# A change to a kernel

A Trainium2 kernel in raw Bass. Each change is traced through the code before it is run; then its result is given, and at the end why.

## The inputs

From the reference program:

~~~python
kernel_name = 'mk_cond_seq_d1_seqx_r4_0b3fc7'
_drawn_inputs = setup_inputs
def setup_inputs(seed: int=0):
    np.random.seed(seed)
    _w = jnp.asarray
    def _rec_inputs():
        import jax
        import jax.numpy as jnp
        _rk = jax.random.key(seed)
        x = -0.0003929 + 0.9999 * jax.random.normal(jax.random.fold_in(_rk, 1), (128, 64, 256), jnp.float32)
        _lenS = 64 - jax.random.randint(jax.random.fold_in(_rk, 7), (128,), 0, max(1, 64 // 4) + 1, jnp.int32)
        _lenS2 = 64 - jax.random.randint(jax.random.fold_in(_rk, 8), (128,), 0, max(1, 64 // 4) + 1, jnp.int32)
        cond_256 = -0.0209273 + 1.04763 * jax.random.normal(jax.random.fold_in(_rk, 11), (128, 64), jnp.float32)
        return (x, cond_256)
    x, cond_256 = _rec_inputs()
    def _L0_cond_setup():
        import jax, jax.numpy as jnp
        import numpy as np
        EPS = 1e-06
        def act_quant(x):
            scale = 127.0 / jnp.clip(jnp.max(jnp.abs(x), axis=-1, keepdims=True), 1e-05, None)
            return jnp.clip(jnp.round(x * scale), -128.0, 127.0) / scale
        def weight_quant(w):
            scale = 1.0 / jnp.clip(jnp.mean(jnp.abs(w)), 1e-05, None)
            return jnp.clip(jnp.round(w * scale), -1.0, 1.0) / scale
        key = jax.random.key(seed)
        k0, k1, k2, k3, k4 = jax.random.split(key, 5)
        B, S, D, FF, C = (4, 1024, 256, 1024, 64)
        return {'x': jax.random.normal(k0, (B, S, D), jnp.float32), 'cond': jax.random.normal(k1, (B, C), jnp.float32), 'norm_w': jax.random.normal(k2, (D, C), jnp.float32) * 0.02, 'up_w': jax.random.normal(k3, (2 * FF, D), jnp.float32) * 0.02, 'down_w': jax.random.normal(k4, (D, FF), jnp.float32) * 0.02}
    _L0_cond_all = _L0_cond_setup()
    _L0_cond_in = {k: v for k, v in _L0_cond_all.items() if k in ('norm_w', 'up_w', 'down_w')}
    del _L0_cond_all
    return {'x': x, 'cond_256': cond_256, 'L0_cond_norm_w': _L0_cond_in['norm_w'], 'L0_cond_up_w': _L0_cond_in['up_w'], 'L0_cond_down_w': _L0_cond_in['down_w']}
def setup_inputs(seed=0):
    import zlib
    import numpy as np
    out = dict(_drawn_inputs(seed))
    spreads = {}
    factors = {'cond_256': 8.0, 'L0_cond_norm_w': 8.0}
    for name, (base, spread) in spreads.items():
        noise = np.random.default_rng([zlib.crc32(name.encode()), seed]).standard_normal(out[name].shape)
        drawn = base * np.exp(spread * noise) if base else spread * noise
        out[name] = jnp.asarray(drawn.astype(out[name].dtype))
    for name, factor in factors.items():
        out[name] = (out[name] * factor).astype(out[name].dtype)
    return out
~~~

## The kernel

This version passes the check below. Parts that the changes do not touch are left out, as marked.

~~~python
import concourse.bass as bass
from concourse import mybir
from contextlib import ExitStack
def cond_bitlinear_ffn(nc: bass.Bass, x, cond_norm, up_wT, down_wT, out):
    fp32, fp16, bf16 = mybir.dt.float32, mybir.dt.float16, mybir.dt.bfloat16
    int16, int32 = mybir.dt.int16, mybir.dt.int32
    ALU, ACT, AX = mybir.AluOpType, mybir.ActivationFunctionType, mybir.AxisListType
    P = 128
    B, S, D = x.shape
    C = cond_norm.shape[0]
    FF = down_wT.shape[0]
    KD = D // P
    NF = FF // P
    NG = 4
    TOK = NG * P
    NT = B * S // TOK
    G = NT * NG
    BT = TOK // S
    SP_B = P // BT
    CW = 512
    NJ = FF // CW
    VAL, GATE = 0, 1
    AHEAD = 2
    F32G = 2
    XS, HS, QS, US, HA = 6, 3, 6, 3, 4
    DEQ, YS, LATE = 16, 4, 5
    W0, W1 = 8, 60
    NP = (W1 - W0) // 2
    NB = KD * 2
    EPS = 1e-6
    QMIN = 1e-5
    TINY = 1e-30
    TOP, H_ROOM = 2.0 ** 10, 2.0 ** -2
    EXP_BITS = 0x7F800000
    x_tiles = x.rearrange("b s d -> (b s) d").rearrange("(t p n) d -> t p (n d)", p=P, n=NG)
    out_tiles = out.rearrange("b s d -> (b s) d").rearrange("(t p n) d -> t p (n d)", p=P, n=NG)
    def quantised(g):
        return max(0, min(G, g - (2 if g < 20 else 1 if g < W1 + 2 else 0)))
    def downed(g):
        behind = 5 if g < 10 else 4 if g < 24 else 3 if g < G else 0
        return max(0, min(G, g - behind))
    def paired(g):
        return W0 <= g < W1
    def hcount(g):
        return g + 1 - F32G if g < W0 else W0 - F32G + g - W1 + 1
    def hgroup(i):
        return i + F32G if i < W0 - F32G else W1 + i - (W0 - F32G)
    def last_unit(place):
        return NJ * W0 - 1 - (NJ * W0 - 1 - place) % US
    def vals(g, j):
        if g < W0:
            return NJ * g + j + 1
        if g < W1:
            return NJ * W0 + g - W0 + 1
        return NJ * W0 + W1 - W0 + NJ * (g - W1) + j + 1
    def hs(g, j):
        if g < W0:
            return NJ * g + j + 1
        if g < W1:
            return NJ * W0 + 3 * ((g - W0) // 2) + (3 if j else 1 + (g - W0) % 2)
        return NJ * W0 + 3 * NP + NJ * (g - W1) + j + 1
    scale_dram = nc.dram_tensor("scale_dram", [B, D], fp32).ap()
    ctx = ExitStack()
    with ctx:
        def sb(name, shape, dt):
            return ctx.enter_context(nc.sbuf_tensor(name, shape, dt))
        def pb(name, shape, dt=fp32):
            return ctx.enter_context(nc.psum_tensor(name, shape, dt))
        def sem(name):
            return ctx.enter_context(nc.semaphore(name))
        ident = sb("ident", [P, P], fp32)
        ident_bf = sb("ident_bf", [P, P], bf16)
        ones = sb("ones", [P, P], fp32)
        half_neg = sb("half_neg", [P, NG], fp32)
        eps = sb("eps", [P, NG], fp32)
        table = sb("table", [P, 1], fp32)
        cn_sb = sb("cn_sb", [C, B + D], fp32)
        cond_sb, norm_sb = cn_sb[:, 0:B], cn_sb[:, B:B + D]
        scaleT = sb("scaleT", [P, KD, BT], fp32)
        hT32 = sb("hT32", [P, F32G, KD, P], fp32)
        cond_rep = sb("cond_rep", [C, BT, SP_B], fp32)
        scale_nat = sb("scale_nat", [P, D], fp32)
        scale_tok = sb("scale_tok", [P, 2, D], fp32)
        maxima = sb("maxima", [P, 1 + 2 * NJ], fp32)
        chunk_max = sb("chunk_max", [P, 2], fp32)
        top = sb("top", [4, NJ], fp32)
        top_low = sb("top_low", [4, NJ], fp32)
        top_pow = sb("top_pow", [4, NJ], fp32)
        top_diag = sb("top_diag", [4, NJ, 4], fp32)
        power = sb("power", [P, 1 + 2 * NJ], fp32)
        recip = sb("recip", [P, 1 + 2 * NJ], fp32)
        comp = sb("comp", [P, NJ, 2], fp32)
        w_in = sb("w_in", [P, NJ, 2, KD, CW], fp32)
        w_hi = sb("w_hi", [P, NJ, 2, KD, CW], fp16)
        w_lo = sb("w_lo", [P, NJ, 2, KD, CW], fp16)
        wt_raw = w_in[:, 0, :, :, :].rearrange("p s k c -> p (s k) c")
        wt_full = w_in[:, 1, :, :, :].rearrange("p s k c -> p (s k) c")
        dw = sb("dw", [P, NF, D], fp32)
        dw_abs = sb("dw_abs", [P, NF, D], bf16)
        dw_int = sb("dw_int", [P, NF, D], int16)
        dw_q = sb("dw_q", [P, NF, D], bf16)
        dsum = sb("dsum", [P, 1], fp32)
        dmean = sb("dmean", [P, 1], fp32)
        drec = sb("drec", [P, 1], fp32)
        dmean127 = sb("dmean127", [P, 1], fp32)
        x_sb = sb("x_sb", [P, XS, NG, D], fp32)
        squares_out = sb("squares_out", [P, 2, NG, D], bf16)
        msq = sb("msq", [P, 2, NG], fp32)
        msq_eps = sb("msq_eps", [P, 2, NG], fp32)
        rms = sb("rms", [P, 2, NG], fp32)
        rms_s = sb("rms_s", [P, 2, NG], fp32)
        h = sb("h", [P, 2, D], fp32)
        h_hl = sb("h_hl", [P, 2, 2, D], fp16)
        hp = sb("hp", [P, 2, 2, NB, P], fp32)
        hp_hl = sb("hp_hl", [P, 2, 2, 2, NB, P], fp16)
        hpT = sb("hpT", [P, 2, 2, 2, NB, P], fp16)
        wt_hi = sb("wt_hi", [P, 4, CW], fp16)
        wt_lo = sb("wt_lo", [P, 4, CW], fp16)
        u_two = sb("u_two", [P, CW], fp32)
        u_three = sb("u_three", [P, CW], fp32)
        val_one = sb("val_one", [P, CW], fp32)
        val_two = sb("val_two", [P, CW], fp32)
        hT = sb("hT", [P, HS, 2, KD, P], fp16)
        gel = sb("gel", [P, US + 1, CW], fp32)
        act_h = sb("act_h", [P, HA, NJ, CW], fp32)
        tmax = sb("tmax", [P, 2], fp32)
        tmax_last = sb("tmax_last", [P, 4], fp32)
        tclip = sb("tclip", [P, 2], fp32)
        trec = sb("trec", [P, 2], fp32)
        trec127 = sb("trec127", [P, 2], fp32)
        deq = sb("deq", [P, DEQ], fp32)
        q_int = sb("q_int", [P, 2, FF], int16)
        q_bf = sb("q_bf", [P, 2, FF], bf16)
        qT = sb("qT", [P, QS, NF, P], bf16)
        y_sc = sb("y_sc", [P, YS, D], fp32)
        y_out = sb("y_out", [P, 2, NG, D], fp32)
        ps_gate = [pb(f"ps_gate{i}", [P, CW]) for i in range(US)]
        ps_val = [pb(f"ps_val{i}", [P, CW]) for i in range(US)]
        ps_y = [pb(f"ps_y{i}", [P, CW]) for i in range(2)]
        ps_chainU, ps_one, ps_two = ps_gate[2], ps_gate[1], ps_val[2]
        ps_awake, ps_scaleT, ps_rep = ps_gate[2], ps_val[2], ps_val[2]
        ps_xT, ps_nat, ps_chain = ps_y[0], ps_y[1], ps_y[1]
        cond_loaded = sem("cond_loaded")
        w_loaded = [[sem(f"w_loaded{j}{s}") for s in range(2)] for j in range(NJ)]
        dw_loaded = sem("dw_loaded")
        x_first = [sem(f"x_first{i}") for i in range(F32G)]
        x_loaded = [sem(f"x_loaded{i}") for i in range(XS)]
        scale_stored = sem("scale_stored")
        scale_loaded = [sem(f"scale_loaded{i}") for i in range(2)]
        hT_loaded = [sem(f"hT_loaded{i}") for i in range(HS)]
# ... lines 151 to 223 left out
        def _(sp):
            def load_w(j, s):
                sp.dma_start(w_in[:, j, s, :, :], up_wT[:, j, s, :, :]).then_inc(w_loaded[j][s], 16)
            def load_x(t):
                if t >= XS:
                    sp.wait_ge(y_summed, NG * (t - XS + 1))
                sp.dma_start(x_sb[:, t % XS, :, :].rearrange("p n d -> p (n d)"), x_tiles[t, :, :])\
                    .then_inc(x_loaded[t % XS], 16)
            def load_scale(t):
                if t == 1:
                    sp.wait_ge(scale_stored, 16)
                if t >= 2:
                    last = NG * (t - 1) - 1
                    if paired(last):
                        sp.wait_ge(pair_mul, last - W0 + 1)
                    else:
                        sp.wait_ge(hmul_ready, hcount(last))
                rows = scale_dram[BT * t:BT * (t + 1), :].unsqueeze(1).broadcast_to([BT, SP_B, D])
                sp.dma_start(scale_tok[:, t % 2, :], rows).then_inc(scale_loaded[t % 2], 16)
            def turn_h(g):
                i = hcount(g) - 1
                sp.wait_ge(lo_ready, hcount(g))
                if i >= HS:
                    sp.wait_ge(val_ready, vals(hgroup(i - HS), NJ - 1))
                sp.dma_start_transpose(out=hT[:, i % HS, :, :, :].rearrange("p s k t -> p (s k) t"),
                                       in_=h_hl[:, g % 2, :, :].rearrange("p s d -> p (s d)"))\
                    .then_inc(hT_loaded[i % HS], 16)
            def turn_pair(i, part):
                sp.wait_ge(pair_lo, 2 * i + part + 1)
                if i >= 2:
                    sp.wait_ge(two_ready, 2 * (i - 1))
                sp.dma_start_transpose(out=hpT[:, i % 2, part, :, :, :].rearrange("p s b t -> p (s b) t"),
                                       in_=hp_hl[:, i % 2, part, :, :, :].rearrange("p s b t -> p (s b t)"))\
                    .then_inc((own_loaded, sums_loaded)[part][i % 2], 16)
            def turn_q(g):
                sp.wait_ge(q_ready, g + 1)
                if g >= QS:
                    sp.wait_ge(y_ready, g - QS + 1)
                sp.dma_start_transpose(out=qT[:, g % QS, :, :], in_=q_bf[:, g % 2, :])\
                    .then_inc(qT_loaded[g % QS], 16)
            def store(t):
                sp.wait_ge(y_summed, NG * (t + 1))
                sp.dma_start(out_tiles[t, :, :], y_out[:, t % 2, :, :].rearrange("p n d -> p (n d)"))\
                    .then_inc(y_stored[t % 2], 16)
# ... lines 268 to 282 left out
            def loads(g):
                t, n = g // NG, g % NG
                if n == (0 if paired(g) else 2) and t + 2 < NT:
                    load_scale(t + 2)
                if g in (4, 6, 9):
                    load_x({4: 3, 6: 4, 9: 5}[g])
                done, before = downed(g - 2) // NG, downed(g - 3) // NG
                for i in range(before, min(done, NT - 1)):
                    store(i)
                    if i + XS < NT:
                        load_x(i + XS)
            def turn_quantised(g):
                for i in range(quantised(g - 1), min(quantised(g), G - 1)):
                    turn_q(i)
            for g in range(F32G, W0):
                if g + AHEAD < W0:
                    turn_h(g + AHEAD)
                elif g + 1 == W0:
                    turn_pair(0, 0)
                    turn_pair(0, 1)
# ... lines 303 to 314 left out
                loads(g)
                turn_quantised(g)
                loads(g + 1)
            turn_quantised(W1 - 1)
            for g in range(W1, G + 2):
                if g + AHEAD < G:
                    turn_h(g + AHEAD)
                turn_quantised(g)
                loads(g)
            for n in range(NG):
                if n < NG - 1:
                    sp.wait_ge(y_summed, NG * (NT - 1) + n + 1)
                else:
                    sp.wait_ge(last_y, 1)
                sp.dma_start(out_tiles[NT - 1, :, n * D:(n + 1) * D], y_out[:, (NT - 1) % 2, n, :])\
                    .then_inc(y_stored[(NT - 1) % 2], 16)
            sp.wait_ge(y_stored[0], 16 * (NT // 2))
            sp.wait_ge(y_stored[1], 16 * (NT // 2 - 1 + NG))
        @block.gpsimd
        def _(pool):
            def rms_of(t, lo=0, hi=NG):
                i = t + 1 if t or lo else 0
                pool.wait_ge(msq_ready, i + 1)
                nc.gpsimd.tensor_tensor(msq_eps[:, t % 2, lo:hi], msq[:, t % 2, lo:hi], eps[:, lo:hi], ALU.add)\
                    .then_inc(rms_step, 1)
                pool.wait_ge(rms_step, i + 1)
                if t >= 2:
                    pool.wait_ge(rms_s_ready, t - 1)
                if t == 2:
                    pool.wait_ge(h_ready, NJ * F32G)
                nc.gpsimd.tensor_tensor(rms[:, t % 2, lo:hi], msq_eps[:, t % 2, lo:hi], half_neg[:, lo:hi], ALU.pow)\
                    .then_inc(rms_ready, 1)
            def low_part(g):
                pool.wait_ge(hi_ready, hcount(g))
                nc.gpsimd.tensor_tensor(h_hl[:, g % 2, 1, :], h[:, g % 2, :], h_hl[:, g % 2, 0, :], ALU.subtract)\
                    .then_inc(lo_ready, 1)
            def pair_sums(i):
                pool.wait_ge(pair_mul, 2 * i + 2)
                if i >= 2:
                    pool.wait_ge(pair_lo, 2 * (i - 1))
                own, sums = hp[:, i % 2, 0, :, :], hp[:, i % 2, 1, :, :]
                nc.gpsimd.tensor_tensor(sums[:, 0, :], own[:, 2, :], own[:, 3, :], ALU.add).then_inc(pair_sum, 1)
                nc.gpsimd.tensor_tensor(sums[:, 2, :], own[:, 0, :], own[:, 2, :], ALU.subtract).then_inc(pair_sum, 1)
                pool.wait_ge(pair_sum, 4 * i + 1)
                nc.gpsimd.tensor_tensor(sums[:, 1, :], sums[:, 0, :], own[:, 0, :], ALU.subtract).then_inc(pair_sum, 1)
                pool.wait_ge(pair_sum, 4 * i + 3)
                nc.gpsimd.tensor_tensor(sums[:, 3, :], own[:, 1, :], sums[:, 1, :], ALU.subtract).then_inc(pair_sum, 1)
            def pair_low(i, part):
                pool.wait_ge(pair_hi, 2 * i + part + 1)
                nc.gpsimd.tensor_tensor(hp_hl[:, i % 2, part, 1, :, :], hp[:, i % 2, part, :, :],
                                        hp_hl[:, i % 2, part, 0, :, :], ALU.subtract).then_inc(pair_lo, 1)
            def pair_second(i):
                g = W0 + 2 * i + 1
                pool.wait_ge(val_added, 2 * i + 1)
                pool.wait_ge(gelu_ready, NJ * (g + 1))
                pool.wait_ge(qint_ready, g - HA + 1)
                nc.gpsimd.tensor_tensor(act_h[:, g % HA, 1, :], val_two[:, :], gel[:, US, :], ALU.mult)\
                    .then_inc(pair_h, 1)
            def weight_sum(n):
                if n == 0:
                    pool.wait_ge(wlo_ready, 2)
                    pool.wait_ge(whi_ready, 2)
                    pool.wait_ge(val_ready, NJ * F32G)
                    pool.wait_ge(w_loaded[1][GATE], 16)
                    pool.wait_ge(w_loaded[1][VAL], 16)
                if n % 2 == 1:
                    pool.wait_ge(wt_sum, n)
                left, right = ((w_in[:, 1, VAL, 0, :], w_in[:, 1, GATE, 0, :]), (w_in[:, 1, VAL, 1, :], wt_raw[:, 0, :]),
                               (w_in[:, 1, VAL, 1, :], w_in[:, 1, VAL, 0, :]), (w_in[:, 1, GATE, 1, :], wt_raw[:, 1, :]))[n]
                nc.gpsimd.tensor_tensor(wt_raw[:, n, :], left, right, ALU.subtract).then_inc(wt_sum, 1)
            def weight_sum_low(n):
                pool.wait_ge(wt_scaled, n + 1)
                nc.gpsimd.tensor_tensor(wt_lo[:, n, :], wt_full[:, n, :], wt_hi[:, n, :], ALU.subtract).then_inc(wt_ready, 1)
            def sum_y(g):
                t, n = g // NG, g % NG
                if n == 0 and t >= 2:
                    pool.wait_ge(y_stored[t % 2], 16 * (t // 2))
                if g >= G - LATE:
                    pool.wait_ge(q_ready, G)
                pool.wait_ge(y_scaled, g + 1)
                nc.gpsimd.tensor_tensor(y_out[:, t % 2, n, :], y_sc[:, g % YS, :], x_sb[:, t % XS, n, :], ALU.add)\
                    .then_inc(y_summed, 1)
            nc.gpsimd.memset(half_neg[:, :], -0.5).then_inc(const_ready, 1)
            nc.gpsimd.memset(eps[:, :], EPS).then_inc(const_ready, 1)
            nc.gpsimd.memset(ident[:, :], 0.0).then_inc(const_ready, 1)
            nc.gpsimd.memset(ones[:, :], 1.0).then_inc(const_ready, 1)
            pool.wait_ge(const_ready, 4)
            nc.gpsimd.affine_select(out=ident[:, :], in_=ident[:, :], compare_op=ALU.not_equal, fill=1.0,
                                    base=0, pattern=[[-1, P]], channel_multiplier=1).then_inc(const_ready, 1)
            nc.gpsimd.memset(tmax_last[:, :], QMIN).then_inc(identb_ready, 1)
            pool.wait_ge(const_ready, 5)
            nc.gpsimd.tensor_copy(ident_bf[:, :], ident[:, :]).then_inc(identb_ready, 1)
            rms_of(0, 0, F32G)
            rms_of(0, F32G, NG)
            low_part(2)
            low_part(3)
            rms_of(1)
            def sum_downed(g):
                for i in range(downed(g - 2), min(downed(g - 1), G - 1)):
                    sum_y(i)
            def next_rms(g):
                if g % NG == 1 and g // NG + 1 < NT:
                    rms_of(g // NG + 1)
            for g in range(F32G, W0):
                if g + AHEAD < W0:
                    low_part(g + AHEAD)
                else:
                    pair_sums(g + AHEAD - W0)
                    pair_low(g + AHEAD - W0, 0)
                    pair_low(g + AHEAD - W0, 1)
                sum_downed(g)
                next_rms(g)
                if g < 6:
                    weight_sum(g - 2)
                if g == 5:
                    weight_sum_low(0)
                if g >= 6:
                    weight_sum_low(g - 5)
            weight_sum_low(3)
            rms_of(W0 // NG + 1)
            for i in range(NP):
                g = W0 + 2 * i
                if i >= 1:
                    pair_second(i - 1)
                sum_downed(g)
                if i + 2 < NP:
                    pair_sums(i + 2)
                    pair_low(i + 2, 0)
                    pair_low(i + 2, 1)
                elif i + 2 == NP:
                    low_part(W1)
                    low_part(W1 + 1)
                if g % NG == 2 and g // NG + 2 < NT:
                    rms_of(g // NG + 2)
                sum_downed(g + 1)
            pair_second(NP - 1)
            for g in range(W1, G + 2):
                if g + AHEAD < G:
                    low_part(g + AHEAD)
                sum_downed(g)
        @block.scalar
        def _(act):
            def square(t, n):
                if t == 0 and n < F32G:
                    act.wait_ge(x_first[n], 16)
                elif n == 0 or (t == 0 and n == F32G):
                    act.wait_ge(x_loaded[t % XS], 16 * (t // XS + 1))
                if n == 0 and t >= 2:
                    act.wait_ge(rms_ready, t)
                return nc.scalar.activation(squares_out[:, t % 2, n, :], x_sb[:, t % XS, n, :], ACT.Square,
                                            scale=D ** -0.5, accum_out=msq[:, t % 2, n:n + 1])
            def high_part(g):
                i = hcount(g) - 1
                act.wait_ge(hmul_ready, hcount(g))
                if i >= 2:
                    act.wait_ge(hT_loaded[(i - 2) % HS], 16 * ((i - 2) // HS + 1))
                nc.scalar.copy(h_hl[:, g % 2, 0, :], h[:, g % 2, :]).then_inc(hi_ready, 1)
            def w_high(j):
                act.wait_ge(recip_ready, 1 + j)
                for s in (GATE, VAL):
                    col = 1 + 2 * j + (s if j == 0 else 0)
                    nc.scalar.activation(w_hi[:, j, s, :, :], w_in[:, j, s, :, :], ACT.Copy,
                                         scale=recip[:, col:col + 1]).then_inc(whi_ready, 1)
            def gelu(u):
                g, j = u // NJ, u % NJ
                if g < F32G:
                    act.wait_ge(rms_ready, 1)
                    scale = rms[:, 0, g:g + 1]
                else:
                    scale = comp[:, j, GATE:GATE + 1]
                if g == F32G:
                    act.wait_ge(comp_ready, j + 1)
                if u >= NJ * W1:
                    before = ((W1 - 2, 0), (W1 - 1, 0), (W1 - 2, 1))[u % US] if u < NJ * W1 + US else divmod(u - US, NJ)
                    act.wait_ge(h_ready, hs(*before))
                elif u >= US:
                    act.wait_ge(h_ready, u - US + 1)
                act.wait_ge(gate_ready, u + 1)
                nc.scalar.activation(gel[:, u % US, :], ps_gate[u % US][:, :], ACT.Gelu, scale=scale)\
                    .then_inc(gelu_ready, 1)
            def pair_high(i, part):
                if part == 0:
                    act.wait_ge(pair_mul, 2 * i + 2)
                else:
                    act.wait_ge(pair_sum, 4 * i + 4)
                if i >= 2:
                    act.wait_ge((own_loaded, sums_loaded)[part][i % 2], 16 * (i // 2))
                nc.scalar.copy(hp_hl[:, i % 2, part, 0, :, :], hp[:, i % 2, part, :, :]).then_inc(pair_hi, 1)
            def pair_copy(i, n):
                act.wait_ge(u_ready, 3 * i + n + 1)
                if n == 0:
                    act.wait_ge(gelu_ready, NJ * W0 + 4 * i - (2 if i else 0))
                    nc.scalar.copy(ps_one[:, :], ps_chainU[:, :]).then_inc(u_copied, 1)
                else:
                    if i >= 1:
                        act.wait_ge(val_added, 2 * i if n == 1 else 2 * i - 1)
                    nc.scalar.activation((u_two, u_three)[n - 1][:, :], ps_chainU[:, :], ACT.Copy, scale=comp[:, 1, VAL:VAL + 1])\
                        .then_inc(u_copied, 1)
            def pair_gelu(i, n):
                u, g = NJ * W0 + 4 * i + n, W0 + 2 * i + n // 2
                place = (0, 2, 1, US)[n]
                if n == 3:
                    if i >= 1:
                        act.wait_ge(pair_h, i)
                elif i >= 1:
                    act.wait_ge(h_ready, hs(g - 2, n % 2))
                else:
                    act.wait_ge(h_ready, last_unit(place) + 1)
                act.wait_ge(gate_ready, u + 1)
                bank = (ps_gate[0], ps_one, ps_gate[0], ps_chainU)[n]
                nc.scalar.activation(gel[:, place, :], bank[:, :], ACT.Gelu, scale=comp[:, n % 2, GATE:GATE + 1])\
                    .then_inc(gelu_ready, 1)
            def pair_quantise(g):
                act.wait_ge(trec127_ready, g - W0 + 4)
                act.wait_ge(q_ready, g - 1)
                nc.scalar.activation(q_int[:, g % 2, :], act_h[:, g % HA, :, :].rearrange("p j c -> p (j c)"), ACT.Copy,
                                     scale=trec127[:, g % 2:g % 2 + 1]).then_inc(qint_ready, 1)
            def weight_sum_high(n):
                act.wait_ge(wt_sum, n + 1)
                nc.scalar.activation(wt_hi[:, n, :], wt_raw[:, n, :], ACT.Copy, scale=recip[:, 3:4]).then_inc(wt_hi_ready, 1)
            def weight_sum_full(n):
                if n == 0:
                    act.wait_ge(wt_sum, 4)
                    act.wait_ge(wlo_ready, 4)
                    act.wait_ge(whi_ready, 4)
                nc.scalar.activation(wt_full[:, n, :], wt_raw[:, n, :], ACT.Copy, scale=recip[:, 3:4]).then_inc(wt_scaled, 1)
            def last_take():
                act.wait_ge(last_turned[0], 1)
                nc.scalar.copy(qT[:, (G - 1) % QS, 0:NF // NJ, :].rearrange("p f t -> p (f t)"),
                               ps_gate[2][:, :].bitcast(bf16)[:, 0:CW]).then_inc(last_qT[0], 1)
            def scale_y(g):
                if g >= YS:
                    act.wait_ge(y_summed, g - YS + 1)
                act.wait_ge(deq_ready, g + 1)
                act.wait_ge(y_ready, g + 1)
                nc.scalar.activation(y_sc[:, g % YS, :], ps_y[g % 2][:, 0:D], ACT.Copy,
                                     scale=deq[:, g % DEQ:g % DEQ + 1]).then_inc(y_scaled, 1)
            for n in range(F32G):
                nc.scalar.dma_start(x_sb[:, 0, n, :], x_tiles[0, :, n * D:(n + 1) * D]).then_inc(x_first[n], 16)
            act.wait_ge(const_ready, 1)
            nc.scalar.activation(table[:, :], half_neg[:, 0:1], ACT.Gelu).then_inc(table_ready, 1)
            square(0, 0)
            square(0, 1).then_inc(msq_ready, 1)
            square(0, 2)
            square(0, 3).then_inc(msq_ready, 1)
            gelu(0)
            gelu(1)
            w_high(0)
            high_part(2)
            square(1, 0)
            square(1, 1)
            gelu(2)
            high_part(3)
            square(1, 2)
            square(1, 3).then_inc(msq_ready, 1)
            w_high(1)
            def scale_downed(g):
                for i in range(downed(g - 2), min(downed(g - 1), G - 1)):
                    if i == G - 2:
                        last_take()
                    scale_y(i)
            def squares(t, n):
                if 2 <= t < NT:
                    square(t, n)
                    ins = square(t, n + 1)
                    if n == 2:
                        ins.then_inc(msq_ready, 1)
            for g in range(F32G, W0):
                gelu(NJ * g - 1)
                if g + AHEAD < W0:
                    high_part(g + AHEAD)
                else:
                    pair_high(g + AHEAD - W0, 0)
                scale_downed(g)
                if g == 3:
                    act.wait_ge(dw_loaded, 16)
                    nc.scalar.activation(dw_abs[:, :, :], dw[:, :, :], ACT.Abs, accum_out=dsum[:, :])\
                        .then_inc(dsum_ready, 1)
                if g == 5:
                    act.wait_ge(drec_ready, 1)
                    nc.scalar.activation(dw_int[:, :, :], dw[:, :, :], ACT.Copy, scale=drec[:, 0:1])\
                        .then_inc(dwint_ready, 1)
                if 3 <= g < 7:
                    weight_sum_high(g - 3)
                if g >= 6:
                    weight_sum_full(2 * (g - 6))
                    weight_sum_full(2 * (g - 6) + 1)
                if g % NG < 2:
                    squares(g // NG + 1, 2 * (g % NG))
                elif g + 2 >= W0:
                    squares(W0 // NG + 1, 2 * (g + 2 - W0))
                    pair_high(g + 2 - W0, 1)
                gelu(NJ * g)
            gelu(NJ * W0 - 1)
            for i in range(NP):
                g = W0 + 2 * i
                pair_copy(i, 0)
                scale_downed(g)
                pair_gelu(i, 0)
                pair_copy(i, 1)
                for n in range(quantised(g - 1), quantised(g)):
                    pair_quantise(n)
                pair_gelu(i, 1)
                pair_copy(i, 2)
                squares(g // NG + 2, g % NG)
                if i + 2 < NP:
                    pair_high(i + 2, 0)
                elif i + 2 == NP:
                    high_part(W1)
                pair_gelu(i, 2)
                pair_gelu(i, 3)
                if i + 2 < NP:
                    pair_high(i + 2, 1)
                elif i + 2 == NP:
                    high_part(W1 + 1)
                scale_downed(g + 1)
                for n in range(quantised(g), quantised(g + 1)):
                    pair_quantise(n)
            for g in range(W1, G + 2):
                if W1 < g <= G:
                    gelu(NJ * g - 1)
                if g + AHEAD < G:
                    high_part(g + AHEAD)
                scale_downed(g)
                if g < G:
                    gelu(NJ * g)
        @block.vector
        def _(dve):
            count = [0]
            def chain(ins):
                count[0] += 1
                ins.then_inc(setup_step, 1)
                dve.wait_ge(setup_step, count[0])
            def power_of_two(i, lo, hi):
                n = hi - lo
                dve.wait_ge(row_ready, i + 1)
                chain(nc.vector.tensor_reduce(top[0:n, i:i + 1], ps_chain[0:n, 0:P], AX.X, ALU.max))
                chain(nc.vector.tensor_scalar(top_low[0:n, i:i + 1], top[0:n, i:i + 1], TINY, 1.0 / TOP, ALU.max, ALU.mult))
                chain(nc.vector.tensor_scalar(top_pow[0:n, i:i + 1].bitcast(int32), top_low[0:n, i:i + 1].bitcast(int32),
                                              EXP_BITS, None, ALU.bitwise_and))
                nc.vector.tensor_scalar(top_diag[0:n, i, 0:n], ident[0:n, 0:n], top_pow[0:n, i:i + 1], None, ALU.mult)\
                    .then_inc(top_ready, 1)
            def take_power(i, lo, hi):
                dve.wait_ge(spread_ready, i + 1)
                nc.vector.reciprocal(recip[:, lo:hi], ps_chain[:, P:P + hi - lo]).then_inc(recip_ready, 1)
                chain(nc.vector.tensor_copy(power[:, lo:hi], ps_chain[:, P:P + hi - lo]))
            def weight_comp(j):
                lo = 1 + 2 * j
                both = power[:, lo:lo + 2] if j == 0 else power[:, lo:lo + 1].broadcast_to([P, 2])
                nc.vector.tensor_scalar(comp[:, j, :], both, power[:, 0:1], 1.0 / H_ROOM, ALU.mult, ALU.mult)\
                    .then_inc(comp_ready, 1)
            def first_scale():
                dve.wait_ge(scaleT_summed, 1)
                nc.vector.tensor_scalar(scaleT[:, :, :].rearrange("p k b -> p (k b)"), ps_scaleT[:, 0:KD * BT], 1.0, None,
                                        ALU.add).then_inc(scaleT_ready, 1)
                dve.wait_ge(scaleT_ready, 1)
            def take_xT(g):
                dve.wait_ge(xT_turned, g + 1)
                nc.vector.tensor_tensor(hT32[:, g, :, :].rearrange("p k (b s) -> p (k b) s", s=SP_B),
                                        ps_xT[:, 0:D].rearrange("p (c s) -> p c s", s=SP_B),
                                        scaleT[:, :, :].rearrange("p k b -> p (k b)").unsqueeze(2)
                                        .broadcast_to([P, KD * BT, SP_B]), ALU.mult).then_inc(hT32_ready, 1)
            def scale_max():
                dve.wait_ge(nat_summed, 1)
                nc.vector.tensor_scalar(scale_nat[:, :], ps_nat[:, 0:D], 1.0, None, ALU.add).then_inc(scale_ready, 1)
                dve.wait_ge(scale_ready, 1)
                nc.vector.tensor_reduce(maxima[:, 0:1], scale_nat[:, :], AX.X, ALU.max, apply_absolute_value=True)\
                    .then_inc(wmax_ready, 1)
            def scale_first_tile():
                dve.wait_ge(rep_summed, 1)
                nc.vector.tensor_scalar(scale_tok[:, 0, :], ps_rep[:, 0:D], 1.0, None, ALU.add)\
                    .then_inc(scale0_ready, 1)
            def weight_max(j, s):
                col = 1 + 2 * j + s
                dve.wait_ge(w_loaded[j][s], 16)
                if j == 0:
                    nc.vector.tensor_reduce(maxima[:, col:col + 1], w_in[:, j, s, :, :], AX.XY, ALU.max,
                                            apply_absolute_value=True).then_inc(wmax_ready, 1)
                    return
                nc.vector.tensor_reduce(chunk_max[:, s:s + 1], w_in[:, j, s, :, :], AX.XY, ALU.max,
                                        apply_absolute_value=True).then_inc(chunk_ready, 1)
                if s == VAL:
                    dve.wait_ge(chunk_ready, 2)
                    nc.vector.tensor_tensor(maxima[:, 3:4], chunk_max[:, 0:1], chunk_max[:, 1:2], ALU.max)\
                        .then_inc(wmax_ready, 1)
            def weight_low(j, s):
                col = 1 + 2 * j + (s if j == 0 else 0)
                dve.wait_ge(whi_ready, 2 * j + (1 if s == GATE else 2))
                nc.vector.scalar_tensor_tensor(w_lo[:, j, s, :, :], w_in[:, j, s, :, :], recip[:, col:col + 1],
                                               w_hi[:, j, s, :, :], ALU.mult, ALU.subtract).then_inc(wlo_ready, 1)
            def scale_rms(t):
                dve.wait_ge(rms_ready, t + 2)
                nc.vector.tensor_scalar(rms_s[:, t % 2, :], rms[:, t % 2, :], recip[:, 0:1], H_ROOM, ALU.mult, ALU.mult)\
                    .then_inc(rms_s_ready, 1)
            def scale_h(g):
                t, n = g // NG, g % NG
                if n == 0:
                    scale_rms(t)
                if n == 0 or g == F32G:
                    dve.wait_ge(rms_s_ready, t + 1)
                    dve.wait_ge(x_loaded[t % XS], 16 * (t // XS + 1))
                    if t == 0:
                        dve.wait_ge(scale0_ready, 1)
                    else:
                        dve.wait_ge(scale_loaded[t % 2], 16 * ((t + 1) // 2 if t % 2 else t // 2))
                if paired(g):
                    i, m = divmod(g - W0, 2)
                    if i >= 2:
                        dve.wait_ge(pair_lo, 2 * (i - 1))
                    nc.vector.scalar_tensor_tensor(hp[:, i % 2, 0, KD * m:KD * (m + 1), :].rearrange("p k c -> p (k c)"),
                                                   x_sb[:, t % XS, n, :], rms_s[:, t % 2, n:n + 1], scale_tok[:, t % 2, :],
                                                   ALU.mult, ALU.mult).then_inc(pair_mul, 1)
                    return
                if hcount(g) > 2:
                    dve.wait_ge(lo_ready, hcount(g) - 2)
# ... lines 730 to 744 left out
            def pair_first_chunk(i, m):
                g = W0 + 2 * i + m
                dve.wait_ge(gelu_ready, NJ * g + 1)
                dve.wait_ge(val_ready, vals(g, 0))
                nc.vector.scalar_tensor_tensor(act_h[:, g % HA, 0, :], ps_val[m][:, :], comp[:, 0, VAL:VAL + 1],
                                               gel[:, m, :], ALU.mult, ALU.mult).then_inc(h_ready, 1)
            def pair_add(i, m):
                dve.wait_ge(two_ready, 2 * i + 2 - m)
                dve.wait_ge(u_copied, 3 * i + 2 + m)
                if i >= 1:
                    if m == 1:
                        dve.wait_ge(pair_h, i)
                    else:
                        dve.wait_ge(h_ready, hs(W0 + 2 * i - 2, 1))
                nc.vector.scalar_tensor_tensor((val_one, val_two)[m][:, :], ps_two[:, :], comp[:, 1, VAL:VAL + 1],
                                               (u_two, u_three)[m][:, :], ALU.mult, ALU.add).then_inc(val_added, 1)
            def pair_first(i):
                g = W0 + 2 * i
                pair_add(i, 0)
                dve.wait_ge(val_added, 2 * i + 2)
                dve.wait_ge(gelu_ready, NJ * (g + 1))
                nc.vector.tensor_tensor(act_h[:, g % HA, 1, :], val_one[:, :], gel[:, 2, :], ALU.mult).then_inc(h_ready, 1)
            def token_scale(g):
# ... lines 768 to 771 left out
                else:
                    dve.wait_ge(h_ready, hs(g, 1))
                nc.vector.tensor_reduce(tmax[:, i:i + 1], act_h[:, g % HA, :, :], AX.XY, ALU.max,
                                        apply_absolute_value=True).then_inc(tmax_ready, 1)
                dve.wait_ge(tmax_ready, g + 1)
                nc.vector.tensor_scalar(tclip[:, i:i + 1], tmax[:, i:i + 1], QMIN, None, ALU.max)\
                    .then_inc(tclip_ready, 1)
                dve.wait_ge(tclip_ready, g + 1)
                nc.vector.reciprocal(trec[:, i:i + 1], tclip[:, i:i + 1]).then_inc(trec_ready, 1)
            def dequant_scale(g):
                if g >= DEQ:
                    dve.wait_ge(y_scaled, g - DEQ + 1)
                nc.vector.tensor_scalar(deq[:, g % DEQ:g % DEQ + 1], tclip[:, g % 2:g % 2 + 1], dmean127[:, 0:1], None,
                                        ALU.mult).then_inc(deq_ready, 1)
            def quantise(g, there=False):
                i = g % 2
                if there:
                    dve.wait_ge(qint_ready, g + 1)
                    dve.wait_ge(qT_loaded[(g - 2) % QS], 16 * ((g - 2) // QS + 1))
                    nc.vector.tensor_copy(q_bf[:, i, :], q_int[:, i, :]).then_inc(q_ready, 1)
                    return
                dve.wait_ge(trec_ready, g + 1)
                nc.vector.tensor_scalar(q_int[:, i, :], act_h[:, g % HA, :, :].rearrange("p j c -> p (j c)"),
# ... lines 795 to 799 left out
            def last_part(lo, hi, i):
                u = NJ * G - 1
                dve.wait_ge(gelu_ready, u + 1)
                dve.wait_ge(last_half, i + 1)
                nc.vector.scalar_tensor_tensor(act_h[:, (G - 1) % HA, NJ - 1, lo:hi], ps_val[(u + i) % US][:, 0:hi - lo],
                                               comp[:, NJ - 1, VAL:VAL + 1], gel[:, u % US, lo:hi], ALU.mult, ALU.mult)\
                    .then_inc(last_h, 1)
                dve.wait_ge(last_h, i + 1)
                nc.vector.tensor_reduce(tmax_last[:, 1 + i:2 + i], act_h[:, (G - 1) % HA, NJ - 1, lo:hi], AX.X, ALU.max,
                                        apply_absolute_value=True).then_inc(last_max, 1)
            def last_group():
                g, i = G - 1, (G - 1) % 2
                dve.wait_ge(identb_ready, 1)
                dve.wait_ge(h_ready, hs(G - 1, 0))
                nc.vector.tensor_reduce(tmax_last[:, 0:1], act_h[:, g % HA, 0, :], AX.X, ALU.max,
                                        apply_absolute_value=True).then_inc(last_max, 1)
                last_part(0, CW // 2, 0)
                last_part(CW // 2, CW, 1)
                dve.wait_ge(last_max, 3)
                nc.vector.tensor_reduce(tclip[:, i:i + 1], tmax_last[:, :], AX.X, ALU.max).then_inc(tclip_ready, 1)
                dve.wait_ge(tclip_ready, g + 1)
                nc.vector.reciprocal(trec[:, i:i + 1], tclip[:, i:i + 1]).then_inc(trec_ready, 1)
# ... lines 822 to 831 left out
            def down_weight_mean():
                dve.wait_ge(dtotal_ready, 1)
                chain(nc.vector.tensor_scalar(dmean[:, :], ps_y[1][:, 0:1], 1.0 / (D * FF), QMIN, ALU.mult, ALU.max))
                nc.vector.reciprocal(drec[:, :], dmean[:, :]).then_inc(drec_ready, 1)
                chain(nc.vector.tensor_scalar(dmean127[:, :], dmean[:, :], 1.0 / 127.0, None, ALU.mult))
            def ternary_down_weights():
                dve.wait_ge(dwint_ready, 1)
                nc.vector.tensor_scalar(dw_q[:, :, :], dw_int[:, :, :], 1.0, -1.0, ALU.min, ALU.max)\
                    .then_inc(dw_ready, 1)
            dve.wait_ge(cond_loaded, 16)
# ... lines 842 to 871 left out
            def quantise_step(g):
                for i in range(quantised(g - 1), quantised(g)):
                    token_scale(i)
                    if g >= 4:
                        dequant_scale(i)
                    quantise(i)
            def scale_step(g):
                for n in range(quantised(g - 1), quantised(g)):
                    token_scale(n)
                    dequant_scale(n)
                    dve.wait_ge(trec_ready, n + 1)
                    dve.wait_ge(qint_ready, n - 1)
                    nc.vector.tensor_scalar(trec127[:, n % 2:n % 2 + 1], trec[:, n % 2:n % 2 + 1], 127.0, None, ALU.mult)\
                        .then_inc(trec127_ready, 1)
            for g in range(F32G, W0):
                if g + AHEAD < W0:
                    scale_h(g + AHEAD)
                else:
                    scale_h(2 * (g + AHEAD) - W0)
                    scale_h(2 * (g + AHEAD) - W0 + 1)
                combine(NJ * g - 1)
                if g == 4:
# ... lines 894 to 900 left out
            for i in range(NP):
# ... lines 902 to 910 left out
                if i + 2 < NP:
                    scale_h(g + 4)
                    scale_h(g + 5)
                elif i + 2 == NP:
                    scale_h(W1)
                    scale_h(W1 + 1)
# ... lines 917 to 922 left out
            for g in range(W1, G):
                if g + AHEAD < G:
                    scale_h(g + AHEAD)
                if g > W1:
                    combine(NJ * g - 1)
# ... lines 928 to 931 left out
        def _(pe):
            def keep_awake(n):
                for _ in range(n):
                    nc.tensor.transpose(ps_awake[:, 0:P], ident[:, :], ident[:, :])
            def first_scale():
                for k in range(KD):
                    ins = nc.tensor.matmul(ps_scaleT[:, k * BT:(k + 1) * BT], norm_sb[:, k * P:(k + 1) * P],
                                           cond_sb[:, 0:BT], start=True, stop=True)
                ins.then_inc(scaleT_summed, 1)
            def turn_x(g):
                pe.wait_ge(x_first[g], 16)
                if g >= 1:
                    pe.wait_ge(hT32_ready, g)
                for k in range(KD):
                    ins = nc.tensor.transpose(ps_xT[:, k * P:(k + 1) * P], x_sb[:, 0, g, k * P:(k + 1) * P], ident[:, :])
                ins.then_inc(xT_turned, 1)
            def rows(i, lo, hi, ready):
                pe.wait_ge(wmax_ready, ready)
                if i >= 1:
                    pe.wait_ge(recip_ready, i)
                nc.tensor.transpose(ps_chain[0:hi - lo, 0:P], maxima[:, lo:hi], ident[:, :]).then_inc(row_ready, 1)
            def spread(i, lo, hi):
                pe.wait_ge(top_ready, i + 1)
                n = hi - lo
                nc.tensor.matmul(ps_chain[:, P:P + n], ones[0:n, :], top_diag[0:n, i, 0:n], start=True, stop=True)\
                    .then_inc(spread_ready, 1)
            def project_f32(bank, g, j, s):
                for k in range(KD):
                    ins = nc.tensor.matmul(bank[:, :], hT32[:, g, k, :], w_in[:, j, s, k, :], start=(k == 0),
                                           stop=(k == KD - 1))
                return ins
            def project(bank, g, j, s):
                if paired(g):
# ... lines 965 to 973 left out
                for k in range(KD):
                    ins = nc.tensor.matmul(bank[:, :], parts[:, 1, k, :], w_hi[:, j, s, k, :], start=False,
                                           stop=(k == KD - 1))
                return ins
            def product(bank, i, part, b, hi, lo, start):
                left = hpT[:, i % 2, part, :, b, :]
                nc.tensor.matmul(bank[:, :], left[:, 0, :], hi, start=start, stop=False, skip_group_check=not start)
                nc.tensor.matmul(bank[:, :], left[:, 0, :], lo, start=False, stop=False, skip_group_check=not start)
                return nc.tensor.matmul(bank[:, :], left[:, 1, :], hi, start=False, stop=True, skip_group_check=not start)
            def own_weight(s, k):
                return w_hi[:, 1, s, k, :], w_lo[:, 1, s, k, :]
            def sum_weight(n):
                return wt_hi[:, n, :], wt_lo[:, n, :]
            def pair(i):
                g = W0 + 2 * i
# ... lines 989 to 1017 left out
            def half(u, s):
                g, j = u // NJ, u % NJ
                if NJ * W1 <= u < NJ * W1 + US:
                    if s == GATE:
                        pe.wait_ge(gelu_ready, NJ * W1)
                    elif u % US < 2:
                        pe.wait_ge(h_ready, hs(W1 - 2 + u % US, 0))
                    else:
                        pe.wait_ge(val_added, 2 * NP)
                elif u >= US:
                    if s == GATE:
                        pe.wait_ge(gelu_ready, u - US + 1)
# ... lines 1030 to 1047 left out
            def last_val():
                g, j, u = G - 1, NJ - 1, NJ * G - 1
                left = hT[:, (hcount(g) - 1) % HS, :, :, :]
                for i in range(2):
                    lo, hi = i * CW // 2, (i + 1) * CW // 2
                    pe.wait_ge(h_ready, hs(*divmod(u - US + i, NJ)))
                    bank = ps_val[(u + i) % US]
                    parts = [(left[:, p, k, :], w, k) for p, w in ((0, w_hi), (0, w_lo), (1, w_hi)) for k in range(KD)]
                    for m, (part, w, k) in enumerate(parts):
                        ins = nc.tensor.matmul(bank[:, 0:CW // 2], part, w[:, j, VAL, k, lo:hi], start=(m == 0),
                                               stop=(m == len(parts) - 1))
                    ins.then_inc(last_half, 1)
            def last_turn():
                pe.wait_ge(identb_ready, 2)
                pe.wait_ge(gelu_ready, NJ * G)
                pe.wait_ge(q_ready, G)
                for j in range(NJ):
                    bank = (ps_gate[2], ps_gate[0])[j][:, :].bitcast(bf16)
                    for f in range(NF // NJ):
                        c = j * CW + f * P
                        ins = nc.tensor.transpose(bank[:, f * P:(f + 1) * P], q_bf[:, (G - 1) % 2, c:c + P], ident_bf[:, :])
                    ins.then_inc(last_turned[j], 1)
            def last_down():
                g = G - 1
                pe.wait_ge(y_scaled, g - 1)
                for f in range(NF):
                    if f % (NF // NJ) == 0:
                        pe.wait_ge(last_qT[f // (NF // NJ)], 1)
                    ins = nc.tensor.matmul(ps_y[g % 2][:, 0:D], qT[:, g % QS, f, :], dw_q[:, f, :], start=(f == 0),
                                           stop=(f == NF - 1))
                ins.then_inc(y_ready, 1)
            def down(g):
                if g == 0:
                    pe.wait_ge(dw_ready, 1)
                if g >= 2:
                    pe.wait_ge(y_scaled, g - 1)
                pe.wait_ge(qT_loaded[g % QS], 16 * (g // QS + 1))
                for f in range(NF):
                    ins = nc.tensor.matmul(ps_y[g % 2][:, 0:D], qT[:, g % QS, f, :], dw_q[:, f, :], start=(f == 0),
                                           stop=(f == NF - 1))
                ins.then_inc(y_ready, 1)
# ... lines 1089 to 1113 left out
            def downs(g):
                for i in range(downed(g - 1), min(downed(g), G - 1)):
                    if i == G - 2:
                        last_turn()
                    down(i)
            def step(g):
                for u in range(NJ * g, NJ * (g + 1)):
                    half(u, GATE)
                    if u < NJ * G - 1:
                        half(u, VAL)
                    else:
                        last_val()
# ... lines 1126 to 1139 left out
def chunks_first(up_w):
    ff, k = 512, 128
    w = up_w.reshape(2, up_w.shape[0] // (2 * ff), ff, up_w.shape[1] // k, k)
    return w.transpose(4, 1, 0, 3, 2).copy()
def kernel(x, cond_256, L0_cond_norm_w, L0_cond_up_w, L0_cond_down_w):
    import numpy as _np
# ... lines 1146 to 1155 left out
    args = [nc.dram_tensor(name, a.shape, _mybir.dt.from_np(a.dtype), kind="ExternalInput").ap()
            for name, a in laid_out.items()]
    out = nc.dram_tensor("out", laid_out["x"].shape, _mybir.dt.float32, kind="ExternalOutput").ap()
    cond_bitlinear_ffn(nc, *args, out)
    r = _run(nc, [laid_out], core_ids=[0])
    return r.results[0]["out"]
~~~

## The check

Each version is built for the chip and then run in the instruction-level simulator with its race detector on. The run must end, and the outputs must be finite and agree with the reference within bounds. A version can fail by a data race, a semaphore race, a deadlock, NaN or inf, wrong values, a read of memory that it has not written, or a refusal by the build. The simulator fills memory that was never written with NaN and refuses most reads of bytes that still belong to an earlier tile.

## Change 1, to the kernel above

~~~diff
--- before.py
+++ after.py
@@ -35,9 +35,9 @@
     x_tiles = x.rearrange("b s d -> (b s) d").rearrange("(t p n) d -> t p (n d)", p=P, n=NG)
     out_tiles = out.rearrange("b s d -> (b s) d").rearrange("(t p n) d -> t p (n d)", p=P, n=NG)
     def quantised(g):
-        return max(0, min(G, g - (2 if g < 20 else 1 if g < W1 + 2 else 0)))
+        return max(0, min(G, g - (2 if g < 20 else 1 if g < W1 else 0)))
     def downed(g):
-        behind = 5 if g < 10 else 4 if g < 24 else 3 if g < G else 0
+        behind = 5 if g < 10 else 4 if g < W1 else 3 if g < G else 0
         return max(0, min(G, g - behind))
     def paired(g):
         return W0 <= g < W1
@@ -422,13 +422,11 @@
                     pair_sums(g + AHEAD - W0)
                     pair_low(g + AHEAD - W0, 0)
                     pair_low(g + AHEAD - W0, 1)
+                if g < 6:
+                    weight_sum(g - 2)
                 sum_downed(g)
                 next_rms(g)
-                if g < 6:
-                    weight_sum(g - 2)
-                if g == 5:
-                    weight_sum_low(0)
-                if g >= 6:
+                if g >= 5:
                     weight_sum_low(g - 5)
             weight_sum_low(3)
             rms_of(W0 // NG + 1)
@@ -583,8 +581,8 @@
                 gelu(NJ * g - 1)
                 if g + AHEAD < W0:
                     high_part(g + AHEAD)
-                else:
-                    pair_high(g + AHEAD - W0, 0)
+                elif g + 1 == W0:
+                    pair_high(0, 1)
                 scale_downed(g)
                 if g == 3:
                     act.wait_ge(dw_loaded, 16)
@@ -594,21 +592,29 @@
                     act.wait_ge(drec_ready, 1)
                     nc.scalar.activation(dw_int[:, :, :], dw[:, :, :], ACT.Copy, scale=drec[:, 0:1])\
                         .then_inc(dwint_ready, 1)
-                if 3 <= g < 7:
+                if 3 <= g < 6:
                     weight_sum_high(g - 3)
-                if g >= 6:
-                    weight_sum_full(2 * (g - 6))
-                    weight_sum_full(2 * (g - 6) + 1)
+                if g == 5:
+                    weight_sum_high(3)
+                    weight_sum_full(0)
+                if g == 6:
+                    weight_sum_full(1)
+                    weight_sum_full(2)
+                if g == 7:
+                    weight_sum_full(3)
                 if g % NG < 2:
                     squares(g // NG + 1, 2 * (g % NG))
                 elif g + 2 >= W0:
                     squares(W0 // NG + 1, 2 * (g + 2 - W0))
-                    pair_high(g + 2 - W0, 1)
                 gelu(NJ * g)
+                if g + 2 >= W0:
+                    pair_high(g + 2 - W0, 0)
             gelu(NJ * W0 - 1)
             for i in range(NP):
                 g = W0 + 2 * i
                 pair_copy(i, 0)
+                if i == 0:
+                    pair_high(1, 1)
                 scale_downed(g)
                 pair_gelu(i, 0)
                 pair_copy(i, 1)
~~~

### Trace

1. Hunks, in order.
- `quantised`: the `- 1` rule now ends at W1=60, not 62. This moves q_int, q_bf, qT, tclip and trec work for groups 58 to 61.
- `downed`: lag 4 now lasts to g=59, not 23. This moves ps_y, y_sc, y_out, x_sb and the stores.
- Pool, g=2..7: `weight_sum` comes before `sum_downed`/`next_rms`. It touches wt_raw, wt_sum, msq and rms.
- ACT, g=6,7: `pair_high(0,1)` moves to the head of g=7. `weight_sum_high(3)` and the four `weight_sum_full` calls spread over g=5..7. `pair_high(g-6,0)` moves to the end of the step.
- ACT, i=0: `pair_high(1,1)` sits after `pair_copy(0,0)`. It touches hp, hp_hl and pair_hi.

Sizes: B·S=8192, TOK=512, NT=16, G=64, NJ=2, KD=2, NP=26.

2. `quantised` by hand: (59)=58 as before, (60)=60 (was 59), (61)=61 (was 60), (62)=62, (64)=64. The DVE step at g=60 takes groups 58 and 59, g=61 takes 60, and g=62 takes 61. ACT's `pair_quantise` range ends at 57 either way, so no group is done twice or skipped.

3. Can group 59 be finished by DVE at g=60? Its chunk 1 comes from Pool `pair_second(25)`. That waits `val_added` 51, `gelu_ready` 120 and `qint_ready` 56. ACT reaches gelu 120 in `pair_gelu(25,3)`, before its W1 loop. `pair_add(25,1)` belongs to DVE's paired work; its call is in lines left out. No printed wait on this path points back at DVE step 60. At g=61, group 60 needs combine(121), and the printed `if g > W1: combine(NJ*g-1)` issues unit 121 there. The rest of that step, and the rest of `token_scale` and `quantise`, are left out.

4. SP with the new ranges: `turn_quantised(59)` sends 57, then g=60 sends `turn_h(62)`, `turn_q(58)`, `turn_q(59)`. `turn_q(59)` waits `q_ready` 60 and `y_ready` 54. The q_bf double buffer needs group 57 turned before 59 is written, and 57 is sent earlier on SP. `turn_h(63)` now follows `turn_q(59)`, but group 59 does not depend on group 63. At g=61, `turn_q(60)` waits `y_ready` 55. No loop forms.

5. `downed` by hand: (23)=19, (24)=20, (40)=36, (59)=55, (60)=57, (63)=60, (64)=64. PE runs down(55) and down(56) at g=60. down(56) waits `y_scaled` 55, which is ACT `scale_y(54)` at ACT g=60. That one waits `y_ready` 55 (down(54), issued at g=59) and `y_summed` 51 (`sum_y(50)`, Pool g=56). ACT first passes `high_part(62)`, fed by DVE `scale_h(62)`. ACT g=61 scales 55 and 56; `scale_y(56)` needs `y_summed` 53, met by Pool's sum at g=58.

6. Slots under the longer lag. `turn_q(g)` at step g+2 wants down(g-6), whose issue step is g-2. deq has 16 columns guarded by `y_scaled`. For x_sb, tile t loads at SP step 4t-14, after `y_summed` 4(t-5) from Pool step 4t-15. ACT's squares read it at 4t-8, behind `x_loaded`. Near the end, `sum_y(56)` waits `y_stored[0]` 112, seven even stores, and `store(12)` goes out at SP g=58. `sum_y(60)` needs `store(13)` at SP g=62, which needs `y_summed` 56 from Pool g=61. All are ordered by waits.

7. Pool's moved `weight_sum`. For g=2..4 neither `sum_downed` (`downed(3)=0`) nor `next_rms` issues anything, so only g=5 changes: `low_part(7)`, `weight_sum(3)`, `rms_of(2)`, `weight_sum_low(0)`. `weight_sum(3)` waits `wt_sum` 3, Pool's own count. The w_in bytes it overwrites are protected by the n=0 waits, which still come first. The low calls remain 0, 1, 2, 3.

8. ACT g=5: `weight_sum_high(3)` waits `wt_sum` 4 before `squares(2,2)`, whose last square raises `msq_ready` to 4. `rms_of(2)` waits for that 4. With Pool's old order this would be circular. In the new order Pool's `weight_sum(3)` precedes `rms_of(2)`, and `low_part(7)` is fed by `high_part(7)` earlier in ACT g=5. The circle is cut.

9. `weight_sum_full(0)` at g=5 overwrites w_in[:,1] after waits `wt_sum` 4, `wlo_ready` 4, `whi_ready` 4. Is `wlo_ready` 4 reachable this early? Printed `project` code uses w_hi for group 2 onward and `project_f32` uses w_in; the part of `project` holding w_lo is left out. w_lo chunk 1 is a third of the product as printed in `last_val`, so it should exist before unit 5, ahead of ACT's gelu(9). The fp32 reads are behind `val_ready` 4 through Pool's n=0 wait. The low part reads wt_hi n behind `wt_scaled` n+1; all four highs precede any full on ACT's queue, which the PSUM page of the Trainium skill calls strict FIFO.

10. `pair_hi` counts positions, so the order matters. ACT issues (0,0) at the end of g=6, (0,1) at g=7, (1,0) at the end of g=7, and (1,1) at i=0. The count order 1, 2, 3, 4 matches `2*i+part+1`. Later calls start with (2,0).

11. Pool g=6 stops at `pair_low(0,1)` for `pair_hi` 2. ACT before that does `weight_sum_full(1)`, `(2)`, `squares(3,0)`, gelu(12), `pair_high(0,0)`, gelu(13). Gelu(13) waits `h_ready` 11 and `gate_ready` 14; h for group 6 was turned at SP g=4. `pair_high(0,0)` needs `pair_mul` 2, behind DVE's `scale_h(8)` and `(9)`, which need `rms_ready` 4 from Pool g=5. None needs Pool beyond `pair_low(0,1)`.

12. Pool g=7 stops at `pair_low(1,1)` for `pair_hi` 4. Behind it on Pool are `sum_y(0)`, `weight_sum_low(2)` and `(3)`. ACT gives the 4th only after `pair_copy(0,0)`, which waits `u_ready` 1 and `gelu_ready` 16. So `u_ready` 1 must not need `wt_ready` above 2. `pair` is left out. The printed sums have Winograd's form: `pair_copy(i,0)` moves ps_chainU into ps_one, whose gelu is the first group's gate. That fits chainU holding only own[0] times an own gate weight at that point, before any sum weight. PE would then need own_loaded, fed by `pair_lo` 1. A wait on the sum weights placed ahead of that product would close a loop, but no printed line shows one.

13. Other ACT waits before `pair_high(1,1)`: `scale_y(0)` wants down(0) from PE g=6, with dwint raised at g=5 as before. `weight_sum_full(3)`, `squares(3,2)` and gelu(14), (15) do not touch Pool's tail. `pair_high(1,1)` waits `pair_sum` 8, raised by `pair_sums(1)` before Pool's stall. DVE `scale_h(12)` wants only `pair_lo` 2. SP's `turn_pair(1,1)` follows.

14. Weighing: the counts agree on every engine, the reorders on Pool and ACT match each other, and no buffer loses a guard. The riskiest new dependency is `pair_high(1,1)` behind `u_ready` 1. It closes if the first chain product uses own weights alone, as `pair_copy`'s transfer to ps_one indicates. The forecast is a pass, with deadlock at that point as the remaining risk.

Verdict before the run: it passes the check (chance of passing: 71 in 100).

### Result

The version passed the check. It also gave the right result on a Trainium2 chip.

## Why change 1 passed

A near version deadlocked:

~~~text
DeadlockException: Deadlock detected!
simulate(): machine quiescent with 31 timeline(s) still parked — deadlock:
  core 0 I-1299: parked on SemWait { wait: SyncWait { sync_type: semaphore, id: 136, ant_name: Some("wt_sum"), wait_mode: sem_ge_imm, wait_value: Some(4), wait_reg: None }, receive_overhead_ns: 8 }
  core 0 I-2706: parked on SemWait { wait: SyncWait { sync_type: semaphore, id: 187, ant_name: Some("gelu_ready"), wait_mode: sem_ge_imm, wait_value: Some(11), wait_reg: None }, receive_overhead_ns: 11 }
[cut]
~~~

From that version to this one:

~~~diff
--- before.py
+++ after.py
@@ -423,8 +423,8 @@
                     pair_low(g + AHEAD - W0, 0)
                     pair_low(g + AHEAD - W0, 1)
+                if g < 6:
+                    weight_sum(g - 2)
                 sum_downed(g)
                 next_rms(g)
-                if g < 6:
-                    weight_sum(g - 2)
                 if g >= 5:
                     weight_sum_low(g - 5)
~~~

The easiest place to break was a loop between Pool and ACT at g=5. ACT issues `weight_sum_high(3)`, which runs `act.wait_ge(wt_sum, n + 1)` with value 4, before `squares(2, 2)`. The second square of that call brings `msq_ready` to 4, after increments 1 and 2 for tile 0 and 3 for tile 1. Pool's `next_rms(5)` calls `rms_of(2)`, where i=3, so `pool.wait_ge(msq_ready, i + 1)` also needs 4.

The near version issued `next_rms(g)` before `weight_sum(g - 2)`. Pool therefore waited for `msq_ready` 4 ahead of the instruction that makes `wt_sum` 4, and ACT waited for `wt_sum` 4 ahead of the squares. The message prints that wait: `wt_sum`, value 4. Its `gelu_ready` 11 is likely a downstream wait, since ACT has issued only up to `gelu(9)` and `gelu(10)` comes at the end of g=5.

Here `weight_sum(g - 2)` stands before `sum_downed(g)` and `next_rms(g)`. Its own waits (`wt_sum` 3 at n=3) are met by earlier Pool work, so ACT goes on to the squares and `rms_of(2)` follows. The rule comes from the code and the message: a wait holds back everything later in that engine's program. The chip's right result is a separate, stated fact.

The trace in hindsight. The forecast was right. Step 8 decided it: it names the circle through `wt_sum` 4 and `msq_ready` 4 that the near version hit. Step 6 is false in "whose issue step is g-2": with lag 4, `downs` issues group j at step j+5, so down(g-6) is issued at step g-1, still before g+2. Step 1 is false in "for groups 58 to 61": only groups 59 and 60 change step; 58 stays at g=60 and 61 at g=62. Step 13 is false in "wants only `pair_lo` 2": `scale_h(12)` opens tile 3, so it also runs `scale_rms(3)`, which waits for `rms_ready` 5 from Pool's `rms_of(W0 // NG + 1)`, behind the stall at `pair_low(1, 1)`, besides its waits on `rms_s_ready`, `x_loaded` and `scale_loaded`. Step 9 on when w_lo is ready, and step 12 on what `u_ready` 1 needs, rested on left-out parts of `project` and `pair`. The pass shows that no wait there closed a loop; it does not confirm the guessed contents. Step 14 ranked that doubt above the circle of step 8.

To carry over. When a wait is moved earlier on one engine, as `weight_sum_high(3)` was ahead of `squares(2, 2)`, list the increments now behind it and check that the engine it waits for needs none of them before its own increment.
